# A change to a kernel

A Trainium2 kernel in Tile. Each change is traced through the code before it is run; then its result is given, and at the end why.

## The inputs

From the reference program:

~~~python
kernel_name = 'mk_seq_preln_d1_jaxref_r8_28c167'
~~~

The reference program's inputs, by name, type and shape:

~~~text
L0_attn_hidden_states: float32 [4, 1024, 256]
L0_attn_in_proj_w: float32 [768, 256]
L0_attn_dt_proj_w: float32 [256, 128]
L0_attn_dt_proj_b: float32 [256]
L0_attn_A_log: float32 [256, 32]
L0_attn_D_param: float32 [256]
L0_attn_out_proj_w: float32 [256, 256]
L0_attn_gate_w: float32 [704, 256]
L0_attn_up_w: float32 [704, 256]
L0_attn_down_w: float32 [256, 704]
L0_attn_norm1_w: float32 [256]
L0_attn_norm2_w: float32 [256]
L0_ffn_W1: float32 [1024, 256]
L0_ffn_W2: float32 [256, 1024]
L0_ffn_W3: float32 [1024, 256]
~~~

## The kernel

This version passes the check below.

~~~python
from collections import defaultdict
from contextlib import ExitStack
from functools import partial
import concourse.bass as bass
import concourse.tile as tile
from concourse import mybir
from concourse._compat import with_exitstack
F32 = mybir.dt.float32
AF = mybir.ActivationFunctionType
ALU = mybir.AluOpType
PSUM = bass.MemoryType.PSUM
DRAM = bass.MemoryType.DRAM
P = 128
BATCH, SEQ, DM = 4, 1024, 256
DFF = 704
HID = 1024
T = 512
TT = T // P
EPS = 1e-5
CZ, CXB, CC, CDT = 0, 256, 384, 640
@with_exitstack
def tile_block(ctx: ExitStack, tc: tile.TileContext, a, out):
    nc = tc.nc
    wp = ctx.enter_context(tc.tile_pool(name="w", bufs=1))
    p1 = ctx.enter_context(tc.tile_pool(name="p1", bufs=1))
    p2 = ctx.enter_context(tc.tile_pool(name="p2", bufs=2))
    p3 = ctx.enter_context(tc.tile_pool(name="p3", bufs=3))
    pda = ctx.enter_context(tc.tile_pool(name="pda", bufs=4))
    sm = ctx.enter_context(tc.tile_pool(name="sm", bufs=4))
    dr = ctx.enter_context(tc.tile_pool(name="dr", bufs=2, space=DRAM))
    ps_b = ctx.enter_context(tc.tile_pool(name="ps_b", bufs=1, space=PSUM))
    ps_x = ctx.enter_context(tc.tile_pool(name="ps_x", bufs=1, space=PSUM))
    ps_y = ctx.enter_context(tc.tile_pool(name="ps_y", bufs=1, space=PSUM))
    ps_m = ctx.enter_context(tc.tile_pool(name="ps_m", bufs=4, space=PSUM))
    ctx.enter_context(tc.manual_schedule())
    def dense_psum():
        return ps_m.tile([P, T], F32, tag="dense", name="dense")
    def load(name, shape, src, dtype=F32):
        t = wp.tile(shape, dtype, tag=name, name=name)
        nc.sync.dma_start(out=t, in_=src)
        return t
    def load_x(u):
        u["x"] = p3.tile([P, TT, DM], F32, tag="x", name="x")
        b, c = u["b"], u["c"]
        nc.sync.dma_start(
            out=u["x"], in_=a["x"][b, c * T : (c + 1) * T, :].rearrange("(t p) d -> p t d", p=P)
        )
    us = [{"b": b, "c": c} for b in range(BATCH) for c in range(SEQ // T)]
    load_x(us[0])
    ident = load("ident", [P, P], a["ident"])
    n1 = load("n1", [P, 2], a["n1"])
    win = load("win", [P, 2, 768], a["win"].rearrange("(k p) f -> p k f", p=P))
    dtw = load("dtw", [P, DM], a["dtw"])
    dtb = load("dtb", [P, 2], a["dtb"])
    nega = load("nega", [P, 64], a["alog"])
    n2 = load("n2", [P, 2], a["n2"])
    dpar = load("dpar", [P, 2], a["dpar"])
    rsel = load("rsel", [P, 8, 32], a["rsel"])
    mhalf = wp.tile([P, TT], F32, tag="mhalf", name="mhalf")
    nc.vector.memset(mhalf, -0.5)
    w2h = wp.tile([P, 8, DM], F32, tag="w2h", name="w2h")
    W = {}
    def load_weights():
        W["wo"] = load("wo", [P, 2, DM], a["wo"].rearrange("(k p) f -> p k f", p=P))
        W["wg"] = load("wg", [P, 2, DFF], a["wg"].rearrange("(k p) f -> p k f", p=P))
        W["wu"] = load("wu", [P, 2, DFF], a["wu"].rearrange("(k p) f -> p k f", p=P))
        wd = W["wd"] = wp.tile([P, 6, DM], F32, tag="wd", name="wd")
        nc.sync.dma_start(
            out=wd[:, 0:5, :], in_=a["wd"][0:640, :].rearrange("(k p) f -> p k f", p=P)
        )
        nc.sync.dma_start(out=wd[0:64, 5, :], in_=a["wd"][640:DFF, :])
        W["had"] = load("had", [P, P], a["had"])
        big = W["big"] = p1.tile([P, 8, T], F32, tag="big", name="w2big")
        nc.sync.dma_start(out=big[:, :, 0:DM], in_=a["w2"].rearrange("(k p) f -> p k f", p=P))
    def load_weights2():
        W["w1"] = load("w1", [P, 2, HID], a["w1"].rearrange("(k p) f -> p k f", p=P))
        W["w3"] = load("w3", [P, 2, HID], a["w3"].rearrange("(k p) f -> p k f", p=P))
    load_x(us[1])
    def scale_win():
        for k in range(2):
            nc.vector.tensor_scalar(win[:, k, :], win[:, k, :], n1[:, k : k + 1], None, ALU.mult)
    def scale_weights():
        wo, wg, wu = (W[n] for n in ("wo", "wg", "wu"))
        nc.vector.tensor_scalar(wo, wo, 0.5, None, ALU.mult)
        for k in range(2):
            nc.vector.tensor_scalar(wg[:, k, :], wg[:, k, :], n2[:, k : k + 1], None, ALU.mult)
            nc.vector.tensor_scalar(wu[:, k, :], wu[:, k, :], n2[:, k : k + 1], None, ALU.mult)
    def hadamard(step):
        big = W["big"]
        src, dst = big[:, :, 0:DM], big[:, :, DM:T]
        if step % 2:
            src, dst = dst, src
        h = 1 << step
        for lo in range(8):
            if lo & h:
                continue
            nc.gpsimd.tensor_tensor(dst[:, lo, :], src[:, lo, :], src[:, lo + h, :], ALU.add)
            nc.gpsimd.tensor_tensor(dst[:, lo + h, :], src[:, lo, :], src[:, lo + h, :], ALU.subtract)
    def hadamard_end(k):
        pw = dense_psum().rearrange("p (k d) -> p k d", k=2)
        for j in range(2):
            nc.tensor.matmul(
                pw[:, j, :], lhsT=W["had"], rhs=W["big"][:, k + j, DM:T], start=True, stop=True
            )
        nc.scalar.mul(w2h[:, k : k + 2, :], pw, 1.0 / 32.0)
    def row_stats(u, src, ts, centred=True):
        if 0 in ts:
            u["mv"] = sm.tile([P, 2, TT], F32, tag="mv", name="mv")
        for t in ts:
            junk = p1.tile([P, DM], F32, tag="junk", name="junk")
            nm, ms = u["mv"][:, 0, t : t + 1], u["mv"][:, 1, t : t + 1]
            if centred:
                nc.scalar.activation(
                    junk, src[:, t, :], AF.Identity, scale=-1.0 / (16 * DM), accum_out=nm
                )
            nc.scalar.activation(
                junk,
                src[:, t, :],
                AF.Square,
                bias=nm if centred else 0.0,
                scale=1.0 / 16,
                accum_out=ms,
            )
    def rsqrt_eps(dst, var):
        nc.gpsimd.tensor_scalar(dst, var, EPS, 1.0, ALU.add, ALU.mult)
        nc.gpsimd.tensor_tensor(dst, dst, mhalf, ALU.pow)
    def scaled_rows(dst, src, scale, bias, ts):
        for t in ts:
            nc.scalar.activation(
                dst[:, t, :],
                src[:, t, :],
                AF.Identity,
                bias=bias[:, t : t + 1] if bias is not None else 0.0,
                scale=scale[:, t : t + 1],
            )
    def transposes(u, src):
        u["pt"] = [dense_psum() for _ in range(2)]
        for k in range(2):
            for t in range(TT):
                nc.tensor.transpose(
                    u["pt"][k][:, t * P : (t + 1) * P], src[:, t, k * P : (k + 1) * P], ident
                )
    def transposed(u, name):
        u[name] = p3.tile([P, 2, T], F32, tag="T", name=name)
        for k in range(2):
            nc.scalar.copy(u[name][:, k, :], u["pt"][k])
    def project(w, col, n, src):
        dst = dense_psum()
        for k in range(2):
            nc.tensor.matmul(
                dst[:n],
                lhsT=w[:, k, col : col + n],
                rhs=src[:, k, :],
                start=(k == 0),
                stop=(k == 1),
            )
        return dst
    todo = defaultdict(lambda: defaultdict(list))
    def at(tick, lane, fn, *args):
        todo[tick][lane].append(partial(fn, *args))
    def run(tick, lane):
        for fn in todo[tick].pop(lane, ()):
            fn()
    def gated(tick, u, dst, wa, wb, chunks, src):
        g = [{} for _ in chunks]
        def pe(i, name, w):
            c, n = chunks[i]
            g[i][name] = project(W[w], c * P, n, u[src])
        def silus():
            for i, (_, n) in enumerate(chunks):
                g[i]["si"] = p3.tile([P, T], F32, tag="si", name="si")
                nc.scalar.activation(g[i]["si"][:n], g[i]["pg"][:n], AF.Silu)
        def up(i):
            n = chunks[i][1]
            g[i]["up"] = p3.tile([P, T], F32, tag="up", name="up")
            nc.scalar.copy(g[i]["up"][:n], g[i]["pu"][:n])
        def product(i):
            c, n = chunks[i]
            nc.gpsimd.tensor_tensor(u[dst][:n, c, :], g[i]["si"][:n], g[i]["up"][:n], ALU.mult)
        three = len(chunks) == 3
        steps = [(i, *s) for s in (("pg", wa), ("pu", wb)) for i in range(len(chunks))]
        for k, step in enumerate(steps):
            at(tick + k // 2, "PE", pe, *step)
        at(tick + 1, "ACTend" if three else "ACT", silus)
        at(tick + 2, "ACT", up, 0)
        for i in range(1, len(chunks)):
            at(tick + 2, "ACTend", up, i)
        at(tick + 2, "POOL", product, 0)
        for i in range(1, len(chunks)):
            at(tick + 3, "POOL", product, i)
    def add_rows(tick, u, lhs, rhs, per_tick, lane="PE"):
        po = {}
        def pe(t):
            if t % 2 == 0:
                po[t // 2] = dense_psum().rearrange("p (t d) -> p t d", t=2)
            left, right = lhs(), rhs()
            n = len(left)
            for k in range(n):
                nc.tensor.matmul(
                    po[t // 2][:, t % 2, :],
                    lhsT=left[k][:, t * P : (t + 1) * P],
                    rhs=right[k],
                    start=(k == 0),
                    stop=(k == n - 1),
                )
        def add(i):
            hr = u["hr"][:, 2 * i : 2 * i + 2, :]
            nc.vector.tensor_tensor(hr, hr, po[i], ALU.add)
        for t in range(TT):
            at(tick + t // per_tick, lane, pe, t)
            if t % 2:
                at(tick + t // per_tick + 1, "DVE", add, t // 2)
    def pre(u, H):
        s = {}
        def small():
            s["small"] = t = sm.tile([P, 4, TT], F32, tag="s", name="s")
            rr, nmr = t[:, 0, :], t[:, 1, :]
            nc.gpsimd.tensor_scalar(rr, u["mv"][:, 1, :], 1.0 + EPS, EPS * EPS, ALU.mult, ALU.add)
            nc.gpsimd.tensor_tensor(rr, rr, mhalf, ALU.pow)
            nc.gpsimd.tensor_tensor(nmr, u["mv"][:, 0, :], rr, ALU.mult)
            nc.gpsimd.tensor_scalar(nmr, nmr, 16.0, None, ALU.mult)
            s["rr"], s["nmr"] = rr, nmr
        def small_end():
            r1, nm1 = (s["small"][:, i, :] for i in (2, 3))
            rsqrt_eps(r1, u["mv"][:, 1, :])
            nc.gpsimd.tensor_tensor(nm1, u["mv"][:, 0, :], r1, ALU.mult)
            nc.gpsimd.tensor_scalar(nm1, nm1, 16.0, None, ALU.mult)
            u["r1"], u["nm1"] = r1, nm1
        def un(ts):
            if 0 in ts:
                s["un"] = p1.tile([P, TT, DM], F32, tag="tok", name="un")
            scaled_rows(s["un"], u["x"], s["rr"], s["nmr"], ts)
        def pe_x():
            s["px"] = project(win, CXB, P, u["ut"])
            s["pr"] = project(win, CDT, P, u["ut"])
        def act_x():
            s["xb"] = p2.tile([P, T], F32, tag="tmp", name="xb")
            nc.scalar.copy(s["xb"], s["px"])
            s["raw"] = p2.tile([P, T], F32, tag="tmp", name="raw")
            nc.scalar.copy(s["raw"], s["pr"])
        def dma_xb():
            u["xbd"] = dr.tile([P, T], F32, tag="xbd", name="xbd")
            nc.sync.dma_start(out=u["xbd"], in_=s["xb"])
        def dma_xr(kv):
            if kv == 0:
                u["xr"] = p2.tile([P, 2, T], F32, tag="xr", name="xr")
            for b in range(4):
                rows = u["xbd"][32 * kv + 8 * b : 32 * kv + 8 * b + 8, :]
                nc.sync.dma_start(
                    out=u["xr"][32 * b : 32 * b + 32, kv, :],
                    in_=rows.unsqueeze(0).broadcast_to([4, 8, T]),
                )
        def pe_dt():
            s["pv"] = [dense_psum() for _ in range(2)]
            for h in range(2):
                nc.tensor.matmul(
                    s["pv"][h], lhsT=dtw[:, h * P : (h + 1) * P], rhs=s["raw"], start=True, stop=True
                )
        def act_dt(h):
            if h == 0:
                for n in ("dt", "du"):
                    s[n] = [p2.tile([P, T], F32, tag=n, name=n) for _ in range(2)]
                u["dtd"] = dr.tile([2, 32, 4, T], F32, tag="dtd", name="dtd")
                u["ud"] = dr.tile([2, 32, 4, T], F32, tag="ud", name="ud")
            nc.scalar.activation(s["dt"][h], s["pv"][h], AF.Softplus, bias=dtb[:, h : h + 1])
        def dma_dt(h):
            nc.sync.dma_start(out=u["dtd"][h].rearrange("m b t -> b m t"), in_=s["dt"][h])
        def make_u(h, eng):
            eng.tensor_tensor(s["du"][h], s["dt"][h], u["xr"][:, h, :], ALU.mult)
        def dma_u(h):
            nc.sync.dma_start(out=u["ud"][h].rearrange("m b t -> b m t"), in_=s["du"][h])
        def pe_c(h):
            s["pc"] = project(win, CC + h * P, P, u["ut"])
        def act_c(h):
            if h == 0:
                u["cd"] = dr.tile([2, P, T], F32, tag="cd", name="cd")
            s["cc", h] = p2.tile([P, T], F32, tag="tmp", name="cc")
            nc.scalar.copy(s["cc", h], s["pc"])
        def dma_c(h):
            nc.sync.dma_start(out=u["cd"][h], in_=s["cc", h])
        def pe_z(h):
            s["pz"] = project(win, CZ + h * P, P, u["ut"])
        def act_z(h):
            if h == 0:
                u["zs"] = p2.tile([P, 2, T], F32, tag="zs", name="zs")
            nc.scalar.activation(u["zs"][:, h, :], s["pz"], AF.Tanh, scale=0.5)
        def dve_z(h):
            zs = u["zs"][:, h, :]
            nc.vector.scalar_tensor_tensor(zs, zs, 1.0, s["pz"], ALU.add, ALU.mult)
        if H == 0:
            at(-45, "ACT", row_stats, u, u["x"], range(TT))
            at(-39, "POOL", small)
            at(-37, "POOL", small_end)
            at(-32, "ACT", un, range(TT))
            at(-30, "PE", lambda: transposes(u, s["un"]))
            at(-30, "ACTend", transposed, u, "ut")
            at(-24, "PE", pe_x)
            at(-23, "ACT", act_x)
            at(-23, "SP", dma_xb)
            at(-22, "SP", dma_xr, 0)
            at(-16, "PE", pe_dt)
            at(-16, "PE", pe_c, 0)
            at(-15, "PE", pe_z, 0)
            at(-15, "ACT", act_dt, 0)
            at(-13, "DVE", make_u, 0, nc.vector)
            at(-13, "SP", dma_dt, 0)
            at(-13, "SP", dma_u, 0)
            at(-12, "ACT", act_c, 0)
            at(-12, "ACT", act_dt, 1)
            at(-12, "ACT", act_z, 0)
            at(-11, "DVE", dve_z, 0)
            at(-3, "SP", dma_c, 0)
            at(0, "SP", dma_xr, 1)
        else:
            if H > 32:
                at(H - 54, "SP", load_x, u)
            at(H - 45, "ACTend", lambda: row_stats(u, u["x"], (0, 1)))
            at(H - 43, "ACTend", lambda: row_stats(u, u["x"], (2, 3)))
            at(H - 39, "POOL", small)
            at(H - 37, "POOL", small_end)
            at(H - 32, "ACT", un, (0, 1))
            at(H - 31, "ACT", un, (2, 3))
            at(H - 30, "PE", lambda: transposes(u, s["un"]))
            at(H - 30, "ACTend", transposed, u, "ut")
            at(H - 24, "PE", pe_x)
            at(H - 23, "ACT", act_x)
            at(H - 22, "SP", dma_xb)
            at(H - 19, "SPend", dma_xr, 0)
            at(H - 17, "SPend", dma_xr, 1)
            at(H - 16, "PE", pe_dt)
            at(H - 16, "PE", pe_c, 0)
            at(H - 15, "PE", pe_z, 0)
            at(H - 15, "ACT", act_dt, 0)
            at(H - 15, "ACT", act_dt, 1)
            at(H - 14, "ACT", act_c, 0)
            at(H - 14, "ACT", act_z, 0)
            at(H - 13, "DVE", dve_z, 0)
            at(H - 13, "POOL", make_u, 0, nc.gpsimd)
            at(H - 13, "SPend", dma_dt, 0)
            at(H - 11, "SPend", dma_c, 0)
            at(H - 11, "SPend", dma_u, 0)
        at(H - 10, "PE", pe_c, 1)
        at(H - 9, "ACT", act_c, 1)
        at(H - 9, "PE", pe_z, 1)
        at(H - 8, "ACT", act_z, 1)
        at(H - 8, "DVE", dve_z, 1)
        at(H - 1, "SPend", dma_c, 1)
        at(H + 5, "SPend", dma_dt, 1)
        at(H + 5, "POOL", make_u, 1, nc.gpsimd)
        at(H + 7, "SPend", dma_u, 1)
    def post(u, E):
        s = {}
        def hr(ts):
            if 0 in ts:
                u["hr"] = p2.tile([P, TT, DM], F32, tag="hr", name="hr")
            scaled_rows(u["hr"], u["x"], u["r1"], u["nm1"], ts)
        def small2():
            t = sm.tile([P, 2, TT], F32, tag="s2", name="s2")
            r3 = t[:, 1, :]
            rsqrt_eps(r3, u["mv"][:, 1, :])
            s["r3"] = r3
        def small3():
            t = sm.tile([P, 2, TT], F32, tag="s2", name="s2")
            nm, r4 = t[:, 0, :], t[:, 1, :]
            nm16, var = u["mv"][:, 0, :], u["mv"][:, 1, :]
            rsqrt_eps(r4, var)
            nc.gpsimd.tensor_tensor(nm, nm16, r4, ALU.mult)
            nc.gpsimd.tensor_scalar(nm, nm, 16.0, None, ALU.mult)
            s["r4"], s["nm"] = r4, nm
        def hn(scale, bias):
            s["tok"] = p1.tile([P, TT, DM], F32, tag="tok", name="hn")
            scaled_rows(s["tok"], u["hr"], s[scale], s[bias] if bias else None, range(TT))
        def big(name):
            u[name] = p1.tile([P, 8, T], F32, tag="big", name=name)
        def store():
            b, c = u["b"], u["c"]
            nc.sync.dma_start(
                out=out[b, c * T : (c + 1) * T, :].rearrange("(t p) d -> p t d", p=P), in_=u["hr"]
            )
        at(E + 3, "ACT", hr, (0, 1))
        at(E + 4, "ACT", hr, (2, 3))
        add_rows(
            E + 3,
            u,
            lambda: [u["yt"][:, k, :] for k in range(2)],
            lambda: [W["wo"][:, k, :] for k in range(2)],
            4,
            "PEend",
        )
        at(E + 5, "ACTend", lambda: row_stats(u, u["hr"], (0, 1), False))
        at(E + 6, "ACTend", lambda: row_stats(u, u["hr"], (2, 3), False))
        at(E + 7, "POOL", small2)
        at(E + 8, "ACT", hn, "r3", None)
        at(E + 9, "PE", lambda: transposes(u, s["tok"]))
        at(E + 9, "ACTend", transposed, u, "ht")
        at(E + 9, "POOL", lambda: nc.gpsimd.tensor_tensor(u["hr"], u["hr"], u["x"], ALU.add))
        at(E + 10, "PE", big, "m")
        sizes = [min(P, DFF - c * P) for c in range(6)]
        chunks = list(enumerate(sizes))
        for i in range(2):
            gated(E + 10 + 3 * i, u, "m", "wg", "wu", chunks[3 * i : 3 * i + 3], "ht")
        add_rows(
            E + 18,
            u,
            lambda: [u["m"][:n, c, :] for c, n in enumerate(sizes)],
            lambda: [W["wd"][:n, c, :] for c, n in enumerate(sizes)],
            1,
        )
        at(E + 20, "ACTend", lambda: row_stats(u, u["hr"], (0, 1)))
        at(E + 22, "ACTend", lambda: row_stats(u, u["hr"], (2, 3)))
        at(E + 23, "POOL", small3)
        at(E + 24, "ACT", hn, "r4", "nm")
        at(E + 25, "PE", lambda: transposes(u, s["tok"]))
        at(E + 25, "ACTend", transposed, u, "xt")
        at(E + 26, "PE", big, "g")
        chunks8 = [(c, P) for c in range(8)]
        for i in range(3):
            gated(E + 26 + 3 * i, u, "g", "w1", "w3", chunks8[3 * i : 3 * i + 3], "xt")
        add_rows(
            E + 36,
            u,
            lambda: [u["g"][:, c, :] for c in range(8)],
            lambda: [w2h[:, c, :] for c in range(8)],
            1,
        )
        at(E + 43, "SPend", store)
    an = nega.rearrange("p (h j b a) -> p h j b a", h=2, j=4, b=4)
    NQ = 16 * len(us)
    qs = [
        {"u": us[q // 16], "h": q // 8 % 2, "j": q // 2 % 4, "g": q % 2, "n": q % 16}
        for q in range(NQ)
    ]
    def spread(s, dst, src):
        m = 8 * s["j"] + 4 * s["g"]
        rows = s["u"][src][s["h"], m : m + 4].rearrange("q b t -> q (b t)")
        nc.sync.dma_start(
            out=dst.rearrange("p b t -> p (b t)"),
            in_=rows.unsqueeze(0).broadcast_to([32, 4, 4 * T]),
        )
    def dma_da(q):
        s = qs[q]
        s["da"] = pda.tile([P, 4, T], F32, tag="da", name="da")
        spread(s, s["da"], "dtd")
    def dma_ub(q):
        s = qs[q]
        s["ub"] = p2.tile([P, 4, T], F32, tag="ub", name="ub")
        spread(s, s["ub"], "ud")
    def dma_br(q):
        u, h = qs[q]["u"], qs[q]["h"]
        u["br", h] = p2.tile([P, T], F32, tag="br", name="br")
        nc.sync.dma_start(
            out=u["br", h],
            in_=u["xbd"][64 + 32 * h : 96 + 32 * h, :].unsqueeze(1).broadcast_to([32, 4, T]),
        )
    def dma_cr(q):
        s = qs[q]
        if s["g"]:
            s["cr"] = qs[q - 1]["cr"]
            return
        s["cr"] = p2.tile([P, T], F32, tag="cr", name="cr")
        src = s["u"]["cd"][s["h"], 32 * s["j"] : 32 * s["j"] + 32, :]
        nc.sync.dma_start(out=s["cr"], in_=src.unsqueeze(1).broadcast_to([32, 4, T]))
    def exp(q, b):
        s = qs[q]
        da = s["da"][:, b, :]
        nc.scalar.activation(
            da, da, AF.Exp, scale=an[:, s["h"], s["j"], b, s["g"] : s["g"] + 1]
        )
    def carry_of(s):
        return s["u"]["carry"][:, s["h"], s["j"], :, s["g"]]
    def times_b(q, b0):
        s = qs[q]
        u = s["u"]
        first = s["n"] % 8 == 0 and b0 == 0
        if first:
            u["pb"] = ps_b.tile([P, T], F32, tag="b", name="pb")
            nc.scalar.copy(u["pb"], u["br", s["h"]])
        s["bx"] = ps_x.tile([P, 2, T], F32, tag="bx", name="bx")
        by = u["br", s["h"]] if first else u["pb"]
        nc.vector.tensor_tensor(
            s["bx"], s["ub"][:, b0 : b0 + 2, :], by.unsqueeze(1).broadcast_to([P, 2, T]), ALU.mult
        )
    def scan(q, b):
        s = qs[q]
        u = s["u"]
        da = s["da"][:, b, :]
        start = 0.0 if u["c"] == 0 else carry_of(s)[:, b : b + 1]
        nc.vector.tensor_tensor_scan(da, da, s["bx"][:, b % 2, :], start, ALU.mult, ALU.add)
    def times_c(q):
        s = qs[q]
        u = s["u"]
        if u["c"] == 0:
            if s["n"] == 0:
                kept = p2.tile([P, 2, 4, 4, 2], F32, tag="carry", name="carry")
                u["carry"] = us[us.index(u) + 1]["carry"] = kept
            nc.gpsimd.tensor_copy(carry_of(s), s["da"][:, :, T - 1])
        nc.gpsimd.tensor_tensor(
            s["da"], s["da"], s["cr"].unsqueeze(1).broadcast_to([P, 4, T]), ALU.mult
        )
    def sum_states(q):
        s = qs[q]
        u = s["u"]
        first, last = s["n"] % 8 == 0, s["n"] % 8 == 7
        if first:
            u["py"] = ps_y.tile([P, T], F32, tag="y", name="py")
        for b in range(4):
            nc.tensor.matmul(
                u["py"][32 * b : 32 * b + 32, :],
                lhsT=rsel[:, 2 * s["j"] + s["g"], :],
                rhs=s["da"][:, b, :],
                start=first,
                stop=last,
            )
        if last:
            at(2 * q + 4, "DVE", y_dx, u, s["h"])
            at(2 * q + 5, "POOL0", y_z, u, s["h"])
    def y_dx(u, h):
        if h == 0:
            u["yt"] = p3.tile([P, 2, T], F32, tag="T", name="yt")
        nc.vector.scalar_tensor_tensor(
            u["yt"][:, h, :], u["xr"][:, h, :], dpar[:, h : h + 1], u["py"], ALU.mult, ALU.add
        )
    def y_z(u, h):
        nc.gpsimd.tensor_tensor(u["yt"][:, h, :], u["yt"][:, h, :], u["zs"][:, h, :], ALU.mult)
    for k, u in enumerate(us):
        pre(u, 32 * k)
        post(u, 32 * k + 32)
    def weights_ready():
        nc.scalar.activation(nega, nega, AF.Exp)
        nc.vector.tensor_scalar(nega, nega, -1.0, None, ALU.mult)
    at(-31, "ACT", weights_ready)
    at(-34, "DVE", scale_win)
    at(1, "SPend", load_weights)
    at(15, "SPend", load_weights2)
    at(16, "DVE", scale_weights)
    for i in range(3):
        at(11 + 2 * i, "POOL", hadamard, i)
    for i in range(4):
        at(18 + i, "PE", hadamard_end, 2 * i)
    for q in range(0, NQ, 8):
        at(max(2 * q - 8, -22), "SPend", dma_br, q)
    def has(q):
        return 0 <= q < NQ
    tick = min(todo)
    while todo:
        q, half = divmod(tick, 2)
        run(tick, "PE")
        run(tick, "ACT")
        if has(q + 1):
            for b in (2 * half, 2 * half + 1):
                exp(q + 1, b)
        if has(q):
            times_b(q, 2 * half)
            scan(q, 2 * half)
        run(tick, "DVE")
        if has(q):
            scan(q, 2 * half + 1)
        run(tick, "POOL0")
        if half == 0 and has(q - 1):
            times_c(q - 1)
        run(tick, "POOL")
        if half == 1 and has(q - 1):
            sum_states(q - 1)
        run(tick, "PEend")
        run(tick, "ACTend")
        run(tick, "SP")
        if half == 1:
            if has(q + 2):
                dma_ub(q + 2)
            if has(q + 3):
                dma_da(q + 3)
            if has(q + 2):
                dma_cr(q + 2)
        run(tick, "SPend")
        assert not todo[tick], (tick, list(todo[tick]))
        del todo[tick]
        tick += 1
def _laid_out(i):
    import numpy as np
    b, j, r = np.meshgrid(np.arange(4), np.arange(4), np.arange(8), indexing="ij")
    half = (32 * j + 8 * b + r).reshape(-1)
    order = np.concatenate([half, P + half])
    def cols(v):
        return v.reshape(2, P).T
    rsel = np.zeros((32, 4, 8, 32), np.float32)
    for m in range(8):
        for q in range(4):
            rsel[:, q, m, 4 * m + q] = 1.0
    had = np.ones((1, 1), np.float32)
    while had.shape[0] < P:
        had = np.block([[had, had], [had, -had]])
    w = {k.split("_", 2)[2]: v for k, v in i.items()}
    win = w["in_proj_w"].T
    laid = {
        "x": w["hidden_states"],
        "win": np.concatenate([win[:, order], win[:, 256:]], axis=1),
        "dtw": w["dt_proj_w"].T[:, order],
        "dtb": cols(w["dt_proj_b"][order]),
        "alog": w["A_log"].reshape(64, 4, 32).transpose(2, 1, 0).reshape(P, 64),
        "dpar": cols(w["D_param"][order]),
        "wo": w["out_proj_w"].T[order],
        "wg": w["gate_w"].T,
        "wu": w["up_w"].T,
        "wd": w["down_w"].T,
        "n1": cols(w["norm1_w"]),
        "n2": cols(w["norm2_w"]),
        "w1": w["W1"].T,
        "w2": w["W2"].T,
        "w3": w["W3"].T,
        "ident": np.eye(P, dtype=np.float32),
        "rsel": rsel.reshape(P, 8, 32),
        "had": had.astype(np.float32),
    }
    return {k: np.ascontiguousarray(v) for k, v in laid.items()}
def kernel(**inputs):
    import concourse.bacc as bacc
    import numpy as np
    from concourse.bass_utils import run_bass_kernel_spmd
    laid = _laid_out({k: np.asarray(v) for k, v in inputs.items()})
    nc = bacc.Bacc("TRN2", target_bir_lowering=False, num_devices=1)
    aps = {
        k: nc.dram_tensor(f"in_{k}", v.shape, mybir.dt.from_np(v.dtype), kind="ExternalInput").ap()
        for k, v in laid.items()
    }
    out = nc.dram_tensor("out_0", (BATCH, SEQ, DM), F32, kind="ExternalOutput").ap()
    with tile.TileContext(nc) as tc:
        tile_block(tc, aps, out)
    r = run_bass_kernel_spmd(nc, [{f"in_{k}": v for k, v in laid.items()}], core_ids=[0])
    return r.results[0]["out_0"]
~~~

## The check

Each version is built for the chip and then run in the instruction-level simulator with its race detector on. The run must end, and the outputs must be finite and agree with the reference within bounds. A version can fail by a data race, a semaphore race, a deadlock, NaN or inf, wrong values, a read of memory that it has not written, or a refusal by the build. The simulator fills memory that was never written with NaN and refuses most reads of bytes that still belong to an earlier tile. Tile gives a tile its slot at its first write; tiles of one tag take their slots in the order in which the code first writes them, while other ready work may be reordered; a deadlock over slots is found when the kernel is built.

## Change 1, to the kernel above

~~~diff
--- before.py
+++ after.py
@@ -18,6 +18,13 @@
 TT = T // P
 EPS = 1e-5
 CZ, CXB, CC, CDT = 0, 256, 384, 640
+def _when(hr, st1, s2, hn1, tr1, m, dn, s3, hn2, tr2, g, o2, st, per):
+    return {"hr": hr, "o1": 3, "st1": st1, "s2": s2, "hn1": hn1, "tr1": tr1, "m": m, "dn": dn,
+            "s3": s3, "hn2": hn2, "tr2": tr2, "g": g, "o2": o2, "st": st, "per": per}
+WHEN = _when(3, 5, 7, 8, 9, (10, 13), 18, 23, 24, 25, (26, 29, 32), 36, 43, 1)
+WHEN_NEXT = _when(3, 5, 7, 7, 8, (9, 12), 16, 21, 21, 22, (23, 26, 29), 32, 38, 2)
+WHEN_A = _when(2, 5, 6, 7, 8, (9, 12), 21, 23, 24, 25, (26, 29, 32), 37, 44, 2)
+WHEN_B = _when(3, 6, 7, 8, 14, (15, 18), 22, 25, 26, 34, (35, 38, 41), 45, 48, 2)
 @with_exitstack
 def tile_block(ctx: ExitStack, tc: tile.TileContext, a, out):
     nc = tc.nc
@@ -123,7 +130,7 @@
             )
     def rsqrt_eps(dst, var):
         nc.gpsimd.tensor_scalar(dst, var, EPS, 1.0, ALU.add, ALU.mult)
-        nc.gpsimd.tensor_tensor(dst, dst, mhalf, ALU.pow)
+        nc.gpsimd.tensor_tensor(dst, dst, mhalf[:, : dst.shape[1]], ALU.pow)
     def scaled_rows(dst, src, scale, bias, ts):
         for t in ts:
             nc.scalar.activation(
@@ -133,24 +140,24 @@
                 bias=bias[:, t : t + 1] if bias is not None else 0.0,
                 scale=scale[:, t : t + 1],
             )
-    def transposes(u, src):
+    def transposes(u, src, n=TT):
         u["pt"] = [dense_psum() for _ in range(2)]
         for k in range(2):
-            for t in range(TT):
+            for t in range(n):
                 nc.tensor.transpose(
                     u["pt"][k][:, t * P : (t + 1) * P], src[:, t, k * P : (k + 1) * P], ident
                 )
-    def transposed(u, name):
+    def transposed(u, name, n=TT):
         u[name] = p3.tile([P, 2, T], F32, tag="T", name=name)
         for k in range(2):
-            nc.scalar.copy(u[name][:, k, :], u["pt"][k])
-    def project(w, col, n, src):
+            nc.scalar.copy(u[name][:, k, 0 : n * P], u["pt"][k][:, 0 : n * P])
+    def project(w, col, n, src, N=T):
         dst = dense_psum()
         for k in range(2):
             nc.tensor.matmul(
-                dst[:n],
+                dst[:n, :N],
                 lhsT=w[:, k, col : col + n],
-                rhs=src[:, k, :],
+                rhs=src[:, k, :N],
                 start=(k == 0),
                 stop=(k == 1),
             )
@@ -161,22 +168,24 @@
     def run(tick, lane):
         for fn in todo[tick].pop(lane, ()):
             fn()
-    def gated(tick, u, dst, wa, wb, chunks, src):
+    def gated(tick, u, dst, wa, wb, chunks, src, N):
         g = [{} for _ in chunks]
         def pe(i, name, w):
             c, n = chunks[i]
-            g[i][name] = project(W[w], c * P, n, u[src])
+            g[i][name] = project(W[w], c * P, n, u[src], N=N)
         def silus():
             for i, (_, n) in enumerate(chunks):
                 g[i]["si"] = p3.tile([P, T], F32, tag="si", name="si")
-                nc.scalar.activation(g[i]["si"][:n], g[i]["pg"][:n], AF.Silu)
+                nc.scalar.activation(g[i]["si"][:n, :N], g[i]["pg"][:n, :N], AF.Silu)
         def up(i):
             n = chunks[i][1]
             g[i]["up"] = p3.tile([P, T], F32, tag="up", name="up")
-            nc.scalar.copy(g[i]["up"][:n], g[i]["pu"][:n])
+            nc.scalar.copy(g[i]["up"][:n, :N], g[i]["pu"][:n, :N])
         def product(i):
             c, n = chunks[i]
-            nc.gpsimd.tensor_tensor(u[dst][:n, c, :], g[i]["si"][:n], g[i]["up"][:n], ALU.mult)
+            nc.gpsimd.tensor_tensor(
+                u[dst][:n, c, :], g[i]["si"][:n, :N], g[i]["up"][:n, :N], ALU.mult
+            )
         three = len(chunks) == 3
         steps = [(i, *s) for s in (("pg", wa), ("pu", wb)) for i in range(len(chunks))]
         for k, step in enumerate(steps):
@@ -188,25 +197,25 @@
         at(tick + 2, "POOL", product, 0)
         for i in range(1, len(chunks)):
             at(tick + 3, "POOL", product, i)
-    def add_rows(tick, u, lhs, rhs, per_tick, lane="PE"):
+    def add_rows(tick, u, lhs, rhs, per_tick, lane="PE", n=TT):
         po = {}
         def pe(t):
             if t % 2 == 0:
                 po[t // 2] = dense_psum().rearrange("p (t d) -> p t d", t=2)
             left, right = lhs(), rhs()
-            n = len(left)
-            for k in range(n):
+            last = len(left) - 1
+            for k in range(last + 1):
                 nc.tensor.matmul(
                     po[t // 2][:, t % 2, :],
                     lhsT=left[k][:, t * P : (t + 1) * P],
                     rhs=right[k],
                     start=(k == 0),
-                    stop=(k == n - 1),
+                    stop=(k == last),
                 )
         def add(i):
             hr = u["hr"][:, 2 * i : 2 * i + 2, :]
             nc.vector.tensor_tensor(hr, hr, po[i], ALU.add)
-        for t in range(TT):
+        for t in range(n):
             at(tick + t // per_tick, lane, pe, t)
             if t % 2:
                 at(tick + t // per_tick + 1, "DVE", add, t // 2)
@@ -348,82 +357,109 @@
         at(H + 5, "SPend", dma_dt, 1)
         at(H + 5, "POOL", make_u, 1, nc.gpsimd)
         at(H + 7, "SPend", dma_u, 1)
-    def post(u, E):
+    def post(u, E, when, t0=0, n=TT, own=False):
         s = {}
+        v = {}
+        N = n * P
+        pairs = [(t, t + 1) for t in range(0, n, 2)]
+        def rows(name):
+            return u[name][:, t0 : t0 + n]
+        def wide(name):
+            return p2.tile([P, 4, T], F32, tag="ub", name=name)[:, 0:2, :].rearrange(
+                "p b (s d) -> p (b s) d", s=2
+            )[:, 0:n, :]
         def hr(ts):
             if 0 in ts:
-                u["hr"] = p2.tile([P, TT, DM], F32, tag="hr", name="hr")
-            scaled_rows(u["hr"], u["x"], u["r1"], u["nm1"], ts)
+                if t0 == 0:
+                    u["hr"] = p2.tile([P, TT, DM], F32, tag="hr", name="hr")
+                v["hr"] = rows("hr")
+            scaled_rows(v["hr"], rows("x"), rows("r1"), rows("nm1"), ts)
         def small2():
             t = sm.tile([P, 2, TT], F32, tag="s2", name="s2")
-            r3 = t[:, 1, :]
-            rsqrt_eps(r3, u["mv"][:, 1, :])
+            r3 = t[:, 1, :n]
+            rsqrt_eps(r3, v["mv"][:, 1, :n])
             s["r3"] = r3
         def small3():
             t = sm.tile([P, 2, TT], F32, tag="s2", name="s2")
-            nm, r4 = t[:, 0, :], t[:, 1, :]
-            nm16, var = u["mv"][:, 0, :], u["mv"][:, 1, :]
+            nm, r4 = t[:, 0, :n], t[:, 1, :n]
+            nm16, var = v["mv"][:, 0, :n], v["mv"][:, 1, :n]
             rsqrt_eps(r4, var)
             nc.gpsimd.tensor_tensor(nm, nm16, r4, ALU.mult)
             nc.gpsimd.tensor_scalar(nm, nm, 16.0, None, ALU.mult)
             s["r4"], s["nm"] = r4, nm
         def hn(scale, bias):
-            s["tok"] = p1.tile([P, TT, DM], F32, tag="tok", name="hn")
-            scaled_rows(s["tok"], u["hr"], s[scale], s[bias] if bias else None, range(TT))
+            if own:
+                if bias is None:
+                    s["tok"] = wide("hn")
+            else:
+                s["tok"] = p1.tile([P, TT, DM], F32, tag="tok", name="hn")
+            scaled_rows(s["tok"], v["hr"], s[scale], s[bias] if bias else None, range(n))
         def big(name):
-            u[name] = p1.tile([P, 8, T], F32, tag="big", name=name)
+            if own:
+                t = pda.tile([P, 4, T], F32, tag="da", name=name)
+                v[name] = t.rearrange("p b (s t) -> p (b s) t", s=2)
+            else:
+                v[name] = p1.tile([P, 8, T], F32, tag="big", name=name)
+        def plus_x():
+            nc.gpsimd.tensor_tensor(v["hr"], v["hr"], rows("x"), ALU.add)
         def store():
-            b, c = u["b"], u["c"]
+            b, lo = u["b"], u["c"] * T + t0 * P
             nc.sync.dma_start(
-                out=out[b, c * T : (c + 1) * T, :].rearrange("(t p) d -> p t d", p=P), in_=u["hr"]
+                out=out[b, lo : lo + N, :].rearrange("(t p) d -> p t d", p=P), in_=v["hr"]
             )
-        at(E + 3, "ACT", hr, (0, 1))
-        at(E + 4, "ACT", hr, (2, 3))
+        for i, ts in enumerate(pairs):
+            at(E + when["hr"] + i, "ACT", hr, ts)
         add_rows(
-            E + 3,
-            u,
-            lambda: [u["yt"][:, k, :] for k in range(2)],
+            E + when["o1"],
+            v,
+            lambda: [u["yt"][:, k, t0 * P : t0 * P + N] for k in range(2)],
             lambda: [W["wo"][:, k, :] for k in range(2)],
             4,
             "PEend",
-        )
-        at(E + 5, "ACTend", lambda: row_stats(u, u["hr"], (0, 1), False))
-        at(E + 6, "ACTend", lambda: row_stats(u, u["hr"], (2, 3), False))
-        at(E + 7, "POOL", small2)
-        at(E + 8, "ACT", hn, "r3", None)
-        at(E + 9, "PE", lambda: transposes(u, s["tok"]))
-        at(E + 9, "ACTend", transposed, u, "ht")
-        at(E + 9, "POOL", lambda: nc.gpsimd.tensor_tensor(u["hr"], u["hr"], u["x"], ALU.add))
-        at(E + 10, "PE", big, "m")
+            n,
+        )
+        for i, ts in enumerate(pairs):
+            at(E + when["st1"] + i, "ACTend", lambda ts=ts: row_stats(v, v["hr"], ts, False))
+        at(E + when["s2"], "POOL", small2)
+        lane = "ACTend" if when["hn1"] == when["s2"] else "ACT"
+        at(E + when["hn1"], lane, hn, "r3", None)
+        at(E + when["tr1"], "PE", lambda: transposes(v, s["tok"], n))
+        at(E + when["tr1"], "ACTend", transposed, v, "ht", n)
+        at(E + when["tr1"], "POOL", plus_x)
+        at(E + when["m"][0], "PE", big, "m")
         sizes = [min(P, DFF - c * P) for c in range(6)]
         chunks = list(enumerate(sizes))
-        for i in range(2):
-            gated(E + 10 + 3 * i, u, "m", "wg", "wu", chunks[3 * i : 3 * i + 3], "ht")
+        for i, t in enumerate(when["m"]):
+            gated(E + t, v, "m", "wg", "wu", chunks[3 * i : 3 * i + 3], "ht", N)
         add_rows(
-            E + 18,
-            u,
-            lambda: [u["m"][:n, c, :] for c, n in enumerate(sizes)],
+            E + when["dn"],
+            v,
+            lambda: [v["m"][:n, c, :] for c, n in enumerate(sizes)],
             lambda: [W["wd"][:n, c, :] for c, n in enumerate(sizes)],
-            1,
-        )
-        at(E + 20, "ACTend", lambda: row_stats(u, u["hr"], (0, 1)))
-        at(E + 22, "ACTend", lambda: row_stats(u, u["hr"], (2, 3)))
-        at(E + 23, "POOL", small3)
-        at(E + 24, "ACT", hn, "r4", "nm")
-        at(E + 25, "PE", lambda: transposes(u, s["tok"]))
-        at(E + 25, "ACTend", transposed, u, "xt")
-        at(E + 26, "PE", big, "g")
+            when["per"],
+            n=n,
+        )
+        for i, ts in enumerate(pairs):
+            t = E + when["dn"] + 2 * (i + 1) // when["per"]
+            at(t, "ACTend", lambda ts=ts: row_stats(v, v["hr"], ts))
+        at(E + when["s3"], "POOL", small3)
+        lane = "ACTend" if when["hn2"] == when["s3"] else "ACT"
+        at(E + when["hn2"], lane, hn, "r4", "nm")
+        at(E + when["tr2"], "PE", lambda: transposes(v, s["tok"], n))
+        at(E + when["tr2"], "ACTend", transposed, v, "xt", n)
+        at(E + when["g"][0], "PE", big, "g")
         chunks8 = [(c, P) for c in range(8)]
-        for i in range(3):
-            gated(E + 26 + 3 * i, u, "g", "w1", "w3", chunks8[3 * i : 3 * i + 3], "xt")
+        for i, t in enumerate(when["g"]):
+            gated(E + t, v, "g", "w1", "w3", chunks8[3 * i : 3 * i + 3], "xt", N)
         add_rows(
-            E + 36,
-            u,
-            lambda: [u["g"][:, c, :] for c in range(8)],
+            E + when["o2"],
+            v,
+            lambda: [v["g"][:, c, :] for c in range(8)],
             lambda: [w2h[:, c, :] for c in range(8)],
-            1,
-        )
-        at(E + 43, "SPend", store)
+            when["per"],
+            n=n,
+        )
+        at(E + when["st"], "SPend", store)
     an = nega.rearrange("p (h j b a) -> p h j b a", h=2, j=4, b=4)
     NQ = 16 * len(us)
     qs = [
@@ -524,7 +560,14 @@
         nc.gpsimd.tensor_tensor(u["yt"][:, h, :], u["yt"][:, h, :], u["zs"][:, h, :], ALU.mult)
     for k, u in enumerate(us):
         pre(u, 32 * k)
-        post(u, 32 * k + 32)
+        E = 32 * k + 32
+        if k < len(us) - 2:
+            post(u, E, WHEN)
+        elif k == len(us) - 2:
+            post(u, E, WHEN_NEXT)
+        else:
+            post(u, E, WHEN_A, 0, 2, True)
+            post(u, E, WHEN_B, 2, 2, True)
     def weights_ready():
         nc.scalar.activation(nega, nega, AF.Exp)
         nc.vector.tensor_scalar(nega, nega, -1.0, None, ALU.mult)
~~~

### Trace

1. Hunks in diff order.
 - `_when` and four timetables: tick offsets and `per`.
 - `rsqrt_eps`: `mhalf` is sliced to the width of `dst`.
 - `transposes`, `transposed`, `project`: take a row or column count. They touch the dense PSUM tiles and tag "T".
 - `gated`: gains `N`. It touches tags "si" and "up" and the destination tile.
 - `add_rows`: gains `n`; the inner `n` becomes `last`.
 - `post`: gains `when`, `t0`, `n`, `own`, a dictionary `v`, `wide` on tag "ub", `big` on tag "da", and the moved ticks.
 - Driver: units 0 to 5 take `WHEN`, unit 6 takes `WHEN_NEXT`, unit 7 takes `WHEN_A` and `WHEN_B` as two halves.

2. Does the `mhalf` slice keep shapes equal? For n=2, `t[:, 1, :n]` is [128, 2], so `mhalf[:, :2]` matches. For `r1`, `s["small"][:, 2, :]` is [128, 4], giving `mhalf[:, :4]`. Shapes agree, SBUF only, on Pool.

3. Widths for n=2 have N=256. `project` writes `dst[:n, :256]` from `src[:, k, :256]`. `transposed` writes columns 0 to 255 of each k, exactly the two transposes. `silus` and `up` write and read 256 columns. `v["m"]` is a [128, 4, 512] tile viewed as [128, 8, 256], so `v["m"][:n, c, :]` is 256 wide. No column beyond 255 of these tiles is read. The halves are shape-consistent.

4. `wide`: [128, 4, 512] is cut to [:, 0:2, :] and viewed as four rows of 256, then two rows. Merging `(b s)` is regular, with strides 512 and 256. The second `hn` passes `"nm"`, so `bias is None` is false and `s["tok"]` is reused. Its earlier readers are the transposes at E+8 (A) and E+14 (B), before the rewrites at E+24 and E+26.

5. Slots for unit 7, E=256. The last scan is q=127, at ticks 254 and 255; `sum_states(127)` is at 257. Tag "ub" has two buffers, and the halves take one each at 263 and 264. Tag "da" has four, and the halves take four: A m at 265, B m at 271, A g at 282, B g at 291. Tag "T" has three: yt7 at 242, xt6 at 246, htA at 264, htB at 270, xtA at 281, xtB at 290. Each replaced tile has its last use earlier: ht6 by 238, yt7 at 259, xt6 by 255, htA by 270. None is held by a later reader.

6. Is `yt` ready for unit 7? `y_dx` for h=1 is at 2·127+4=258 on DVE and `y_z` at 259 in POOL0. The output projection is at E+3=259 in PEend, traced after POOL0. `u["hr"]` is made by half A at 258 and half B's rows are written at 259 ACT; both adds come at 260 DVE. The order holds.

7. PSUM at tick 270: A's PE lane traces pu4 and pu5, then B's two transposes, with pu3 still unread. That is five dense tiles for four buffers. The release of pu3 is `up(0)` in ACT at 270, which waits on pu3's matmul of tick 269. No earlier ACT work needs B's transposes, so PE waits and proceeds. No cycle shows in the dependencies; how the builder's manual schedule treats this wait is not printed.

8. Order inside a tick is PE, ACT, DVE, POOL0, POOL, PEend, ACTend. For `WHEN` the third g group starts at 32: `product(1)` is at 35 and o2 is 36, so every chunk exists. The timings equal the former ones, including the statistics at 18+2 and 18+4.

9. `WHEN_NEXT`, E=224, first half. Statistics at 5 and 6, `small2` at 7 in POOL. Since hn1 equals s2, `hn` goes to ACTend at 7, after POOL. Transposes at 8, m groups at 9 and 12. The last m products are at 12+3=15 in POOL and dn is 16. Matmuls for t=0,1 at 16 and t=2,3 at 17; adds at 17 and 18 in DVE; statistics at 16+2//2=17 and 16+4//2=18 in ACTend. `small3` at 21 POOL, hn2 at 21 ACTend, transposes at 22. All ordered.

10. `WHEN_NEXT`, second half: does g finish before `o2`=32? `for i, t in enumerate(when["g"])` gives 23, 26, 29. Group 0 (chunks 0-2) products are at 25 and 26; group 1 (3-5) at 28 and 29. Group 2 is `chunks8[6:9]`, two chunks. PE at 29: pg6, pg7; at 30: pu6, pu7; silus at 30; `up` 0 at 31 ACT; `up` 1 at 31 ACTend. `at(tick + 2, "POOL", product, 0)` puts chunk 6 at 31. `at(tick + 3, "POOL", product, i)` puts chunk 7 at 29+3=32, in POOL.

11. `add_rows(E + when["o2"], v, ...)` uses lane "PE" and per 2. So `pe(0)` and `pe(1)` run at tick 224+32=256 in PE. `run(tick, "PE")` precedes `run(tick, "POOL")`. With eight entries in `left`, k=7 issues `lhsT=left[7][:, 0:128]`, then columns 128 to 255 for t=1, from `v["g"][:, 7, :]`. `product(1)`, the only writer of that row, is traced later in the same tick. Dependencies follow traced order, so the multiply becomes a write after read and cannot supply the matmul.

12. What is in those bytes? `v["g"]` is a fresh tile of tag "big" with one buffer. The tile before it is unit 6's `m`, which writes chunks 0 to 5 only. Row 7 last held unit 5's g. The new tile has not written it; the bytes still belong to an earlier tile, and the simulator refuses such a read. t=2 and t=3 at tick 257 are after the product and are sound.

13. Is the same gap in the other tables? `WHEN_A`: last g product 32+3=35, o2 37; last m product 15, dn 21. `WHEN_B`: 41+3=44, o2 45; last m product 18+3=21, dn 22. Both are clear. In B, `small3` at 25 follows statistics at 22+1=23.

14. Weighing. The certain fault is at tick 256 for unit 6: two matmuls read row 7 of `g` one lane before its product is traced. It holds on every schedule, because the trace order itself is wrong. The five-tile moment of step 7 is only a possible build deadlock. If the stale bytes were tolerated, wrong values would follow for 256 rows of unit 6. The forecast is a refused read of another tile's data.

Verdict before the run: it reads memory that it has not written, or goes out of bounds (chance of passing: 4 in 100).

### Result

The version read memory that it had not written, or went out of bounds.

~~~text
RuntimeError: Attempt to read data for sbuf tensor g_5936 (id: 831) accessed memory that's potentially conflicting with
  - g_5295 (line 402, id: 747)
~~~

## Trying a fix

Steps 11 and 12 found it: `g_5936` is unit 6's `g`, likely read at row 7, and `g_5295`, at line 402, is likely unit 5's. `WHEN_NEXT` must place `o2` after `product(1)` at offset 32; step 13 clears the other tables.

~~~diff
--- before.py
+++ after.py
@@ -23,5 +23,5 @@
             "s3": s3, "hn2": hn2, "tr2": tr2, "g": g, "o2": o2, "st": st, "per": per}
 WHEN = _when(3, 5, 7, 8, 9, (10, 13), 18, 23, 24, 25, (26, 29, 32), 36, 43, 1)
-WHEN_NEXT = _when(3, 5, 7, 7, 8, (9, 12), 16, 21, 21, 22, (23, 26, 29), 32, 38, 2)
+WHEN_NEXT = _when(3, 5, 7, 7, 8, (9, 12), 16, 21, 21, 22, (23, 26, 29), 33, 38, 2)
 WHEN_A = _when(2, 5, 6, 7, 8, (9, 12), 21, 23, 24, 25, (26, 29, 32), 37, 44, 2)
 WHEN_B = _when(3, 6, 7, 8, 14, (15, 18), 22, 25, 26, 34, (35, 38, 41), 45, 48, 2)
~~~

With `o2` at 33 the matmuls fall on ticks 257 and 258, after the product of chunk 7 at 256. Their adds fall on 258 and 259, before the store at 262. Unit 7 takes its two dense tiles at 259 in PEend, so four PSUM buffers suffice. The first run passed the build, which eases step 7's concern. A fault in unit 7's halves, hidden until now, is the remaining risk. Chance of passing: 90 in 100.

The patched version passed the check.

The run confirms that `o2` = 33 clears the refusal and that no further fault follows in unit 7; the patched version was not run on a chip. The patch cures the fault: the tick 257 matmuls now take row 7 after its product. It moves the last projection of `WHEN_NEXT` one tick later and leaves its store at offset 38. "step 13 clears the other tables" goes too far: that step counts `WHEN_A` and `WHEN_B`, while `WHEN` is counted in step 8. Moving the last `g` group one tick earlier was another place to try, but no run tested it.

## Why change 1 failed

The deciding rule comes from the code's lane order and Tile's tracking of dependencies in traced order: a write traced after a read becomes a write after read and cannot feed it.

Before the change, the last product at `E + 35` came a tick ahead of the `add_rows` at `E + 36`.

A chip would be harmed as well, since the matmul would consume unit 5's product; not run.

The trace in hindsight. The forecast was right, by the real cause; steps 10 to 12 decided it, and they hold. Step 7 left a doubt about five dense tiles over four buffers at tick 270. The failing version reached the simulator, so the build found no deadlock, and the patched version keeps those ticks and passes the check. In step 14, "one lane before" is loose: the lanes ACT, DVE and POOL0 lie between PE and POOL. The tables that step 13 cleared stand unchanged in the patched version.

To carry over. When a change retimes a table of ticks and lanes, compute the last producer's tick and lane for every chunk and compare it with the first consumer's. In the same tick, the lane order in the loop decides, and PE precedes POOL here.
